# A change to a kernel

A Trainium2 kernel in raw Bass. Each change is traced through the code before it is run; then its result is given, and at the end why.

## The inputs

From the reference program:

~~~python
kernel_name = 'mk_xattn_ffn_d4_seqx_r8_a5e7b9'
~~~

The reference program's inputs, by name, type and shape:

~~~text
x: float32 [4, 256, 256]
ctx_512: float32 [4, 256, 64]
L0_xattn_W_k: float32 [64, 64]
L0_xattn_b_k: float32 [64]
L0_xattn_ln_gamma: float32 [256]
L0_xattn_ln_beta: float32 [256]
L0_ffn_router_weight: float32 [16, 256]
L0_ffn_w_gate: float32 [16, 176, 256]
L0_ffn_w_up: float32 [16, 176, 256]
L0_ffn_w_down: float32 [16, 256, 176]
L0_ffn_ws_gate: float32 [704, 256]
L0_ffn_ws_up: float32 [704, 256]
L0_ffn_ws_down: float32 [256, 704]
L0_ffn_w_shared_gate: float32 [1, 256]
L1_xattn_Wq: float32 [2048, 256]
L1_xattn_w_kc_q: float32 [16, 128, 192]
L1_xattn_w_kc_kv: float32 [16, 128, 64]
L1_xattn_W_qr: float32 [16, 192, 64]
L1_xattn_W_kr: float32 [16, 64, 64]
L1_xattn_Wo: float32 [256, 2048]
L1_ffn_w_gate: float32 [1024, 256]
L1_ffn_w_up: float32 [1024, 256]
L1_ffn_w_down: float32 [256, 1024]
L2_xattn_Wq: float32 [64, 64]
L2_xattn_Wk: float32 [64, 64]
L2_xattn_gamma_raw: float32 []
L2_ffn_router_w: float32 [8, 256]
L2_ffn_down_w: float32 [8, 16, 256]
L2_ffn_up_w: float32 [8, 256, 16]
L3_xattn_Wq: float32 [2048, 256]
L3_xattn_w_kc_q: float32 [16, 128, 192]
L3_xattn_w_kc_kv: float32 [16, 128, 64]
L3_xattn_W_qr: float32 [16, 192, 64]
L3_xattn_W_kr: float32 [16, 64, 64]
L3_xattn_Wo: float32 [256, 2048]
L3_ffn_router_w: float32 [16, 256]
L3_ffn_w_gate: float32 [16, 256, 176]
L3_ffn_w_up: float32 [16, 256, 176]
L3_ffn_w_down: float32 [16, 176, 256]
L3_ffn_sh_gate: float32 [256, 704]
L3_ffn_sh_up: float32 [256, 704]
L3_ffn_sh_down: float32 [704, 256]
L3_ffn_sh_gate_w: float32 [256, 1]
~~~

## The kernel

This version passes the check below. Parts that the changes do not touch are left out, as marked.

~~~python
from contextlib import ExitStack
import numpy as np
import concourse.bass as bass
from concourse import mybir
F32 = mybir.dt.float32
F32R = mybir.dt.float32r
BF16 = mybir.dt.bfloat16
U16 = mybir.dt.uint16
U32 = mybir.dt.uint32
ALU = mybir.AluOpType
ACT = mybir.ActivationFunctionType
AX = mybir.AxisListType
P = 128
B, S, D, C = 4, 256, 256, 64
T = B * S // P
TOK = B * S
KD = D // P
H, HK, CQ, R = 16, 128, 192, 64
# ... lines 19 to 34 left out
        self.eng, self.sem, self.base, self.at, self.trip = eng, sem, 0, 0, 0
# ... lines 36 to 40 left out
        self.base, self.at, self.first, self.per = self.base + self.at - first * per, 0, first, per
# ... lines 42 to 44 left out
        self.base, self.at, self.trip = self.base + (self.first + trips) * self.per, 0, 0
def build(nc, a, out, stages=8):
    ctx = ExitStack()
    with ctx:
        def sb(name, shape, dt=F32):
            return ctx.enter_context(nc.sbuf_tensor(name, shape, dt))
        sems = {}
        def sem(name):
            if name not in sems:
                sems[name] = ctx.enter_context(nc.semaphore(name))
            return sems[name]
        PB = [ctx.enter_context(nc.psum_tensor(f"bank{i}", [P, 512], F32)) for i in range(8)]
        X = sb("X", [P, T, D])
        XN = sb("XN", [P, T, D])
        XT = sb("XT", [P, KD, TOK])
# ... lines 60 to 68 stand in the diff
        epsc = sb("epsc", [P, 2])
        sc8 = sb("sc8", [P, 3, T])
        small = sb("small", [P, 16])
        WB = sb("WB", [P, 3, 2048], BF16)
        WF = sb("WF", [P, 6144])
        RF = sb("RF", [P, 2048])
        PF = sb("PF", [P, 8, D])
        RAW = sb("RAW", [P, 2, 4352])
        iote = sb("iote", [P, E])
        wr01 = sb("wr01", [P, 2, KD * EX])
        wr2 = sb("wr2", [P, KD * E2])
        PH = sb("PH", [P, 10240])
        PR = sb("PR", [P, 9216], F32R)
        XTr = PR[:, 0:4096].rearrange("p (a k n) -> p a k n", a=2, k=KD)
# ... lines 83 to 88 stand in the diff
        wk2 = PH[0:C, 5504:5504 + C]
        n2 = PH[0:C, 5568:5568 + C]
        uT = PH[0:C, 5632:5632 + TOK]
        ctok = PH[:, 6656:7168].rearrange("p (t c) -> p t c", t=T)
        kvdup = PH[:, 7168:8192].rearrange("p (t a c) -> p t a c", t=T, a=2)
        SIM = PH[:, 8192:8192 + T * S].rearrange("p (t s) -> p t s", t=T)
        kvT0 = PH[0:C, 0:TOK]
        kv0 = PH[:, 1024:1024 + T * C].rearrange("p (t c) -> p t c", t=T)
        outT = PH[0:C, 1536:1536 + TOK]
# ... lines 98 to 100 left out
        kt1 = PH[:, 3328:3328 + T * C].rearrange("p (t c) -> p t c", t=T)
        kt2 = PH[:, 3840:3840 + T * C].rearrange("p (t c) -> p t c", t=T)
# ... lines 103 to 113 left out
        idx8 = PH[:, o:o + T * 8].bitcast(U32).rearrange("p (t e) -> p t e", t=T); o += T * 8
        idf = PH[:, o:o + T * 8].rearrange("p (t e) -> p t e", t=T); o += T * 8
        scp = PH[:, o:o + T * 3 * EX // 2].bitcast(BF16).rearrange("p (t c e) -> p t c e", t=T, c=3); o += T * 3 * EX // 2
# ... lines 117 to 129 stand in the diff
        sinq = PH[0:CH, 6144:6656]
        r1 = PH[0:CH, 6656:7680].rearrange("p (q s) -> p q s", q=2)
        r2 = PH[0:CH, 7680:8704].rearrange("p (q s) -> p q s", q=2)
        qr = PH[0:CH, 8704:9728].rearrange("p (q s) -> p q s", q=2)
        W1 = WF[:, :].rearrange("p (k h q) -> p k h q", k=KD, h=H)
        MF = WF[:, 0:2048].rearrange("p (k w) -> p k w", k=KD)
        GF = WF[:, 2048:3072].rearrange("p (h c) -> p h c", h=H)
        RFv = RF[0:CH, :].rearrange("p (h f c) -> p h f c", h=H, f=2)
# ... lines 138 to 146 left out
        XQT = PH[:, 1024:2048].bitcast(BF16).rearrange("p (k n) -> p k n", k=KD)
        qt = PH[:, 2048:4096]
        silq = PH[:, 4096:5120]
        hq = PH[:, 5120:6144]
        hqb = PH[:, 6144:6656].bitcast(BF16)
        hqT = PH[:, 6656:7168].bitcast(BF16)
# ... lines 153 to 162 stand in the diff
        a2T = PH[:, 0:1024]
        FUSED = (6, 5)
        def fused_bank(l, n):
            return PB[4 + n % 4] if l == 0 else PB[6 + n % 2]
        def fuse_copy(l, n, copy):
            src = fused_bank(l, n)
            g, part = divmod(n, FUSED[l])
            if part == 0:
                return copy(RF[0:CH, g * 512:(g + 1) * 512], src[0:CH, :])
            if part == 1:
                return copy(PF[:, 2 * g:2 * g + 2, :], src[:, :].rearrange("p (g d) -> p g d", g=2))
            if l == 0:
                k, q = divmod(part - 2, 2)
                h = 4 * g + 2 * q
                return copy(W1[:, k, h:h + 2, :], src[:, 0:2 * CQ].rearrange("p (h q) -> p h q", h=2))
            if part == 2:
                return copy(GF[:, 4 * g:4 * g + 4, :], src[:, 0:256].rearrange("p (h c) -> p h c", h=4))
            return copy(MF[:, part - 3, g * 256:(g + 1) * 256], src[:, 0:256])
# ... lines 181 to 184 left out
        def _(sp):
            sp.dma_start(X[:, :, :], a["x"].rearrange("b (s p) d -> p (b s) d", p=P)).then_inc(sem("x_loaded"), 16)
            for dst, name in ((ident[:, :], "ident"), (ctxT[0:C, :], "ctxT"), (wkaug, "wkaug"), (wq2, "wq2"), (wk2, "wk2"),
                              (ctok, None), (ropek, "ropek"), (identb[:, :].bitcast(U16), "identb")):
                src = a[name] if name else a["ctx"].rearrange("b (s p) c -> p (b s) c", p=P)
                sp.dma_start(dst, src).then_inc(sem("consts_loaded"), 16)
# ... lines 191 to 196 left out
            def ffn_weights(f):
# ... lines 198 to 202 left out
                with sp.Fori(1, LOOP) as i:
                    for g in range(2):
                        sp.wait_ge(sem("wd_low"), i * 4 + (4 * LOOP * f - 4 + 2 * (g + 1)))
                        sp.dma_start(ring[:, g, :], w[bass.ds(i * 2 + g, 1)].rearrange("g p w -> p (g w)")).then_inc(sem(f"w_full{g}"), 16)
                        sp.wait_ge(sem("spread_done"), i * 8 + (8 * LOOP * f - 8 + 4 * (g + 1)))
                        sp.dma_start(selr[:, g, :].bitcast(U16), sel[:, bass.ds(i * 512 + g * 256, 256)]).then_inc(sem(f"sel_full{g}"), 16)
# ... lines 209 to 240 left out
        def _(pe):
            mm = nc.tensor.matmul
# ... lines 243 to 253 left out
            def context():
                pe.wait_ge(sem("consts_loaded"), 16 * 11)
                pe.wait_ge(sem("ctx_ones"), 1)
                for n in range(2):
                    mm(PB[n][0:C, :], wkaug, ctxT[:, n * 512:(n + 1) * 512], start=True, stop=True).then_inc(sem("kvT_done"), 1)
# ... lines 259 to 261 left out
                mm(PB[3][0:C, 0:C], wq2, wk2, start=True, stop=True).then_inc(sem("n2_done"), 1)
                pe.wait_ge(sem("n2_copied"), 1)
                for n in range(2):
                    mm(PB[4 + n][0:C, :], n2, ctxT[0:C, n * 512:(n + 1) * 512], start=True, stop=True).then_inc(sem("uT_done"), 1)
                pe.wait_ge(sem("kvr_ready"), 1)
                for n in range(2):
                    for q in range(4):
                        t = 4 * n + q
                        last = nc.tensor.transpose(PB[6 + n][:, q * P:(q + 1) * P],
                                                   kvdup[:, t, :, :].rearrange("p a c -> p (a c)"), ident[:, :])
# ... lines 272 to 275 left out
                for t in range(T):
                    b = t // 2
                    last = mm(PB[b][:, (t % 2) * S:(t % 2 + 1) * S], uT[:, t * P:(t + 1) * P], ctxT[0:C, b * S:(b + 1) * S],
                              start=True, stop=True)
                    if t % 2:
# ... lines 281 to 287 stand in the diff
                                  XT[:, k, b * S:(b + 1) * S], start=(k == 0), stop=(k == KD - 1))
                    if b % 2:
                        last.then_inc(sem("l0_out"), 1)
                pe.wait_ge(sem("l0_out_copied"), 2)
                for t in range(T):
                    b = t // 2
                    last = mm(PB[b][:, (t % 2) * S:(t % 2 + 1) * S], outT[:, t * P:(t + 1) * P], kvT0[:, b * S:(b + 1) * S],
# ... lines 295 to 297 left out
            def ffn(f, lnk):
                ln_transposes(lnk)
                pe.wait_ge(sem("router_loaded"), 64)
                wr = wr01[:, f, :].rearrange("p (k e) -> p k e", k=KD)
                for t in range(T):
                    for k in range(KD):
                        last = mm(PB[4][:, t * EX:(t + 1) * EX], XT[:, k, t * P:(t + 1) * P], wr[:, k, :],
                                  start=(k == 0), stop=(k == KD - 1))
                last.then_inc(sem("logits"), 1)
                base = f * 8 * LOOP
                HI_LO = ((0, 0), (0, 1), (1, 0))
# ... lines 309 to 369 left out
            def fuse_step(l, n):
# ... lines 371 to 383 left out
                elif part == 1:
                    for q in range(4):
                        last = mm(dst[(q % 2) * C:(q % 2 + 1) * C, (q // 2) * D:(q // 2 + 1) * D], rKv[:, e, q, :], rWo[:, e, q, :],
                                  start=True, stop=True)
                elif l == 0:
                    k, q2 = divmod(part - 2, 2)
                    for q in range(2):
                        last = mm(dst[:, q * CQ:(q + 1) * CQ], rWq[:, e, 2 * q2 + q, k * P:(k + 1) * P], rKq[:, e, 2 * q2 + q, :],
                                  start=True, stop=True)
                elif part == 2:
                    pe.wait_ge(sem("fuse_copied"), base + 5 * g + 1)
                    for q in range(4):
                        for half in range(2):
                            last = mm(dst[:, q * C:(q + 1) * C], rKqT[:, e, half, q, :], RFv[:, 4 * g + q, half, :],
                                      start=(half == 0), stop=(half == 1))
                else:
                    pe.wait_ge(sem("fuse_copied"), base + 5 * g + 3)
                    k = part - 3
                    for q in range(4):
                        last = mm(dst[:, q * C:(q + 1) * C], rWq[:, e, q, k * P:(k + 1) * P], GF[:, 4 * g + q, :],
                                  start=True, stop=True)
# ... lines 405 to 410 stand in the diff
                def step(b, h):
                    hb, pb = b * H + l * B * H, b * 8 + l * B * 8
                    inside = lambda m: not isinstance(b, int) or 0 <= b * H + m < B * H
# ... lines 414 to 424 stand in the diff
                        last.then_inc(sem("qc_done"), 1)
                    m = h + 4
                    if l == 0 and inside(m):
                        at("rope_read", hb + m)
                        for half in range(2):
                            for k in range(KD):
# ... lines 431 to 496 stand in the diff
                pe.wait_ge(sem("xq_ready"), 1)
                for k in range(KD):
                    for t in range(T):
# ... lines 500 to 503 left out
                def gate_up(t):
# ... lines 505 to 507 left out
                    for m in range(2):
                        for c in range(2):
                            for k in range(KD):
                                last = mm(PB[2 * m + c][:, :], XQT[:, k, t * P:(t + 1) * P], WB[:, m, k * I1 + c * 512:k * I1 + c * 512 + 512],
                                          start=(k == 0), stop=(k == KD - 1))
# ... lines 513 to 582 left out
        def _(dve):
            v = nc.vector
            link = Chain(dve, sem("dve_chain"))
# ... lines 586 to 590 left out
            def normalize(k, lnk):
                for t in range(T):
                    v.bn_stats(st6[:, t, :], X[:, t, :]).then_inc(sem("dve_stats"), 1)
                for t in range(T):
                    dve.wait_ge(sem("dve_stats"), 8 * k + t + 1)
                    last = v.bn_aggr(mv[:, t, :], st6[:, t, :])
# ... lines 597 to 599 left out
                for t in range(T):
                    last = v.tensor_scalar(XN[:, t, :], X[:, t, :], mv[:, t, 0:1], rstd[:, t:t + 1], ALU.subtract, ALU.mult)
# ... lines 602 to 604 left out
                    return link(last)
                for kk in range(KD):
# ... lines 607 to 617 stand in the diff
                k1 = kt1.rearrange("p (b s) c -> p b s c", b=B)
                k2 = kt2.rearrange("p (b s) c -> p b s c", b=B)
# ... lines 620 to 628 stand in the diff
                v.tensor_copy(kv0, PB[2][:, 0:T * C].rearrange("p (t c) -> p t c", t=T)).then_inc(sem("kv_copied"), 1)
# ... lines 630 to 635 stand in the diff
            def l0_attention():
                normalize(0, 0)
                for b in range(B):
                    dve.wait_ge(sem("l0_sim"), b + 1)
                    for s in range(2):
                        v.bn_stats(st6[:, 2 * b + s, :], PB[b][:, s * S:(s + 1) * S]).then_inc(sem("l0_stats"), 1)
                for t in range(T):
                    dve.wait_ge(sem("l0_stats"), t + 1)
                    last = v.bn_aggr(mv[:, t, :], st6[:, t, :])
# ... lines 645 to 647 left out
                for t in range(T):
                    last = v.tensor_scalar(XN[:, t, :], PB[t // 2][:, (t % 2) * S:(t % 2 + 1) * S], mv[:, t, 0:1],
                                           rstd[:, t:t + 1], ALU.subtract, ALU.mult)
                link(last)
                g8 = gam.unsqueeze(1).to_broadcast([P, T, D])
                b8 = bet.unsqueeze(1).to_broadcast([P, T, D])
                link(v.tensor_tensor(XN[:, :, :], XN[:, :, :], g8, ALU.mult))
                link(v.tensor_tensor(XN[:, :, :], XN[:, :, :], b8, ALU.add))
# ... lines 656 to 721 left out
            def ffn(f, stage, lnk):
# ... lines 723 to 759 left out
                for q in range(4):
                    xs = X[:, 2 * q:2 * q + 2, :]
                    last = v.tensor_tensor(xs, xs, PB[4 + q][:, :].rearrange("p (s d) -> p s d", s=2), ALU.add)
                done(last)
            def attention(l, stage_, lnk):
# ... lines 765 to 767 left out
                def at(name, value):
                    if not isinstance(value, int) or value > 0:
                        dve.wait_ge(sem(name), value)
# ... lines 771 to 776 stand in the diff
                        at("rope_done", hb + (m - 1))
                        v.tensor_tensor(r1[:, m % 2, :], PB[0][0:CH, :], cosq, ALU.mult)
                        v.tensor_tensor(r2[:, m % 2, :], PB[0][0:CH, :], sinq, ALU.mult).then_inc(sem("rope_read"), 1)
                    if inside(h):
                        at("score_done", hb + (h + 1))
# ... lines 782 to 806 stand in the diff
                    step(0, h)
# ... lines 808 to 814 stand in the diff
                        w = rF[:, m, :]
                        if part == 0:
                            dve.wait_ge(sem("winv_ready"), 1)
                            v.tensor_scalar(w, w, winv[:, m:m + 1], -1.0, ALU.mult, ALU.max).then_inc(sem("wq_part"), 1)
                        elif part == 1:
                            dve.wait_ge(sem("wq_part"), 2 * m + 1)
                            v.tensor_scalar(w, w, 1.0, RNE, ALU.min, ALU.add).then_inc(sem("wq_part"), 1)
                        else:
                            dve.wait_ge(sem("wq_part"), 2 * m + 2)
                            v.tensor_scalar(WB[:, m, :], w, RNE, None, ALU.subtract).then_inc(sem("wq_ready"), 1)
                dve.wait_ge(sem("y_added"), B * (l + 1))
                done(v.tensor_copy(small[:, 8:9], small[:, 0:1]))
            def quantized():
                normalize(3, None)
                link(v.tensor_reduce(amax, XN[:, :, :], AX.X, ALU.max, apply_absolute_value=True))
                link(v.tensor_scalar(xs8, amax, 1.0 / 127.0, 1e-5, ALU.mult, ALU.add))
                link(v.reciprocal(xr8, xs8))
                for t in range(T):
                    last = v.tensor_scalar(qt[:, t * D:(t + 1) * D], XN[:, t, :], xr8[:, t:t + 1], -128.0, ALU.mult, ALU.max)
                link(last)
                link(v.tensor_scalar(qt, qt, 127.0, RNE, ALU.min, ALU.add))
                v.tensor_scalar(XQ.rearrange("p t d -> p (t d)"), qt, RNE, None, ALU.subtract).then_inc(sem("xq_ready"), 1)
                dve.wait_ge(sem("w_scales"), 1)
                v.tensor_copy(hs[:, 0:1], amax[:, 0:1]).then_inc(sem("q_bank_free"), 1)
                v.tensor_scalar(sg8, xs8, wsum[:, 0:1], None, ALU.mult).then_inc(sem("q_scale"), 1)
# ... lines 840 to 844 left out
                def hidden(t):
# ... lines 846 to 862 left out
                    v.tensor_scalar(hqb, hq, RNE, None, ALU.subtract).then_inc(sem("q_quant"), 1)
                def add(t, before):
# ... lines 865 to 870 left out
                with dve.Fori(1, T) as t:
                    link.enter(t, 1, 5)
                    hidden(t)
                    add(t, 1).then_inc(sem("q_bank_free"), 1)
# ... lines 875 to 887 left out
            def small_experts(lnk):
# ... lines 889 to 894 left out
                v.tensor_tensor(pm[:, :, e8], lg, over(sc8[:, 0, :]), ALU.subtract).then_inc(sem("logits2_shifted"), 1)
# ... lines 896 to 941 left out
        def _(act):
            sc = nc.scalar
            def normalize(k, lnk):
                act.wait_ge(sem("ln_stat"), k + 1)
                sc.activation(rstd[:, :], mv[:, :, 1], ACT.Sqrt, bias=epsc[:, 0:1]).then_inc(sem("ln_std"), 1)
                for kk in range(KD if lnk is not None else 0):
                    act.wait_ge(sem("ln_T"), 4 * lnk + 1 + kk)
                    sc.copy(XT[:, kk, 0:512], PB[kk][:, :]).then_inc(sem("xt_act"), 1)
            def context():
                for n in range(2):
                    act.wait_ge(sem("kvT_done"), n + 1)
# ... lines 953 to 959 stand in the diff
                sc.activation(small[:, 3:4], small[:, 0:1], ACT.Sigmoid)
            def fuse(l, some):
                for n in some:
                    act.wait_ge(sem("fuse_done"), (0, 24)[l] + n + 1)
                    fuse_copy(l, n, sc.copy).then_inc(sem("fuse_copied"), 1)
            def l0_attention():
                normalize(0, 0)
                for n in range(2):
                    act.wait_ge(sem("l0_out"), n + 1)
                    sc.activation(outT[:, n * 512:(n + 1) * 512], PB[4 + n][0:C, :], ACT.Copy, scale=D ** -0.5).then_inc(sem("l0_out_copied"), 1)
                act.wait_ge(sem("l0_stat"), 1)
                sc.activation(rstd[:, :], mv[:, :, 1], ACT.Sqrt, bias=epsc[:, 1:2]).then_inc(sem("l0_std"), 1)
                fuse(0, range(12))
                act.wait_ge(sem("l0_shift"), 1)
                sc.activation(XN[:, :, :], XN[:, :, :], ACT.Exp).then_inc(sem("l0_exp"), 1)
                fuse(0, range(12, 24))
            def ffn(f, stage, lnk):
# ... lines 977 to 980 left out
                for kk in range(KD):
                    for tg in range(2):
                        n5 = slice(tg * 512, tg * 512 + 512)
                        sc.copy(XTr[:, 0, kk, n5], XT[:, kk, n5]).then_inc(sem("xtr_high"), 1)
                def split(i, j, down):
                    n = i * 4 + (j + base // 2)
                    ahead = isinstance(i, int) and i == 0 and j < 2
                    if down:
                        if not ahead:
                            act.wait_ge(sem("down_done"), i * 8 + (2 * j - 2 + base))
                        sc.copy(WDr[:, 0, j % 2, :], ring[:, j // 2 % 2, j % 2 * 768 + 512:j % 2 * 768 + 768]).then_inc(sem("wd_high"), 1)
                    else:
# ... lines 993 to 996 left out
                        sc.copy(WGr[:, 0, j % 2, :], ring[:, j // 2 % 2, j % 2 * 768:j % 2 * 768 + 512]).then_inc(sem("wg_high"), 1)
                def high(i, u):
# ... lines 999 to 1002 left out
                    sc.copy(HTr[:, 0, u % 2, :], tmu[:, u % 2, :]).then_inc(sem("h_high"), 1)
                def unit(i, u):
# ... lines 1005 to 1008 left out
                    sc.activation(sil[:, u % 2, :], PB[u % 2][:, :], ACT.Silu).then_inc(sem("silu_done"), 1)
                    if u % 2 == 0 and not (isinstance(i, int) and i == LOOP - 1 and u == 6):
# ... lines 1011 to 1016 left out
                sc.activation(pr[:, :, :], pm[:, :, :], ACT.Exp).then_inc(sem("logits_exp"), 1)
# ... lines 1018 to 1024 left out
            def attention(l, stage, lnk):
                normalize(stage, lnk)
                def at(name, value):
                    if not isinstance(value, int) or value > 0:
                        act.wait_ge(sem(name), value)
# ... lines 1030 to 1051 stand in the diff
                        m = (h - 9) // 2
                        act.wait_ge(sem("w1ffn_loaded"), 16)
                        sc.activation(WB[:, m, :], rF[:, m, :], ACT.Abs, accum_out=wsum[:, m:m + 1]).then_inc(sem("w_abs"), 1)
# ... lines 1055 to 1061 stand in the diff
                act.wait_ge(sem("xqT_done"), 1)
                sc.copy(XQT[:, 0, :], PB[0][:, :].bitcast(BF16)).then_inc(sem("xqT_copied"), 1)
                act.wait_ge(sem("q_scale"), 1)
                for t in range(T):
                    if t:
                        act.wait_ge(sem("q_h"), t * 2)
                    for c in range(2):
                        act.wait_ge(sem("q_gu"), t * 4 + (c + 1))
                        sc.activation(silq[:, c * 512:(c + 1) * 512], PB[c][:, :], ACT.Silu, scale=sg8[:, t:t + 1]).then_inc(sem("q_silu"), 1)
                    if stages >= 5:
                        fuse(1, FUSE_SHARE[t])
                    if t:
                        act.wait_ge(sem("q_T"), t)
                        sc.copy(hqT, PB[4][:, :].bitcast(BF16)).then_inc(sem("q_Tcopied"), 1)
                act.wait_ge(sem("q_T"), T)
                sc.copy(hqT, PB[4][:, :].bitcast(BF16)).then_inc(sem("q_Tcopied"), 1)
            def small_experts(lnk):
                normalize(5, lnk)
                act.wait_ge(sem("logits2_shifted"), 1)
                sc.activation(pr[:, :, 0:E2], pm[:, :, 0:E2], ACT.Exp).then_inc(sem("logits2_exp"), 1)
# ... lines 1082 to 1086 left out
                sc.copy(a2T[:, 0:512], PB[0][:, :]).then_inc(sem("a2T_copied"), 1)
# ... lines 1088 to 1105 left out
        def _(pool):
            g = nc.gpsimd
            g.memset(neg1[:, :], -1.0).then_inc(sem("neg1_set"), 1)
            def ffn(f):
                base = f * 8 * LOOP
                for n in range(4):
                    kk, n5 = n // 2, slice(n % 2 * 512, n % 2 * 512 + 512)
# ... lines 1113 to 1115 left out
                def split(i, j, down):
# ... lines 1117 to 1120 left out
                    g.tensor_tensor(dst[:, 1, j % 2, :], ring[:, j // 2 % 2, j % 2 * 768 + lo:j % 2 * 768 + hi], dst[:, 0, j % 2, :].bitcast(F32),
                                    ALU.subtract).then_inc(sem(name + "_low"), 1)
# ... lines 1123 to 1132 left out
            def attention(l):
                pool.wait_ge(sem("stage_done"), (2, 6)[l])
                def at(name, value):
                    if not isinstance(value, int) or value > 0:
                        pool.wait_ge(sem(name), value)
                def step(b, h):
                    hb, pb = b * H + l * B * H, b * 8 + l * B * 8
                    inside = lambda m: not isinstance(b, int) or 0 <= b * H + m < B * H
                    m = h + 4
                    if l == 0 and inside(m):
                        at("rope_read", hb + (m + 1))
                        at("qc_done", hb + (m - 1))
                        for half in range(2):
# ... lines 1146 to 1160 stand in the diff
                    weight_scales()
# ... lines 1162 to 1168 stand in the diff
                pool.wait_ge(sem("neg1_set"), 1)
                g.partition_all_reduce(wtot[:, :], wsum[:, :], P, bass.bass_isa.ReduceOp.add).then_inc(sem("pool_chain"), 1)
                pool.wait_ge(sem("pool_chain"), 1)
                g.tensor_scalar(wsum[:, :], wtot[:, :], 1.0 / (D * I1), 1e-5, ALU.mult, ALU.add).then_inc(sem("w_scales"), 1)
                pool.wait_ge(sem("w_scales"), 1)
                g.tensor_tensor(winv[:, :], wsum[:, :], neg1[:, :], ALU.pow).then_inc(sem("winv_ready"), 1)
# ... lines 1175 to 1182 left out
def bf16_of_01(ones):
    return np.where(ones > 0, 0x3F80, 0).astype(np.uint16)
def layouts(i):
    f = lambda n: np.asarray(i[n])
    c = np.ascontiguousarray
    two = lambda w: c(w.reshape(KD, P, w.shape[1]).transpose(1, 0, 2))
# ... lines 1189 to 1253 left out
~~~

## The check

Each version is built for the chip and then run in the instruction-level simulator with its race detector on. The run must end, and the outputs must be finite and agree with the reference within bounds. A version can fail by a data race, a semaphore race, a deadlock, NaN or inf, wrong values, a read of memory that it has not written, or a refusal by the build. The simulator fills memory that was never written with NaN and refuses most reads of bytes that still belong to an earlier tile.

## Change 1, to the kernel above

~~~diff
--- before.py
+++ after.py
@@ -60,9 +60,9 @@
         A = sb("A", [P, T, S])
         ident = sb("ident", [P, P])
         identb = sb("identb", [P, P], BF16)
-        ones = sb("ones", [P, P])
-        kvaug = sb("kvaug", [P, T, C + 1])
-        kvrT = sb("kvrT", [P, TOK])
+        VW = C + 2
+        keys = sb("keys", [P, 2, TOK], F32R)
+        values = sb("values", [P, 2, T, VW], F32R)
         st6 = sb("st6", [P, T, 6])
         mv = sb("mv", [P, T, 2])
         rstd = sb("rstd", [P, T])
@@ -83,6 +83,10 @@
         WGr = PR[:, 4096:6144].rearrange("p (a j w) -> p a j w", a=2, j=2)
         WDr = PR[:, 6144:7168].rearrange("p (a j w) -> p a j w", a=2, j=2)
         HTr = PR[:, 7168:9216].rearrange("p (a q w) -> p a q w", a=2, q=2)
+        Q2 = PR[:, 0:1024].rearrange("p (g s) -> p g s", g=4)
+        PTr = PR[:, 1024:3072].rearrange("p (q a l s) -> p q a l s", q=2, a=2, l=2)
+        CCr = PR[:, 3072:4096].rearrange("p (q a s) -> p q a s", q=2, a=2)
+        PFr = PR[:, 4096:8192].rearrange("p (a g d) -> p a g d", a=2, g=8)
         ctxT = PH[0:C + 1, 4352:4352 + TOK]
         wkaug = PH[0:C + 1, 5376:5376 + C]
         wq2 = PH[0:C, 5440:5440 + C]
@@ -117,13 +121,8 @@
         twork = PH[:, o:o + S]; o += S
         tmax = PH[:, o:o + 8]; o += 8
         assert o <= 8192
-        qcT = PH[:, 0:2048].rearrange("p (g s) -> p g s", g=8)
-        Ex = PH[:, 2048:3072].rearrange("p (q s l) -> p q s l", q=2, s=2)
-        PT = PH[:, 3072:4096].rearrange("p (q l s) -> p q l s", q=2, l=2)
+        Ex = PH[:, 0:2048].rearrange("p (q s l) -> p q s l", q=4, s=2)
         CC = PH[:, 4096:4608].rearrange("p (q s c) -> p q s c", q=2, s=2)
-        CCT = PH[:, 4608:5120].rearrange("p (q s) -> p q s", q=2)
-        kvb = PH[:, 5120:5376]
-        kvab = PH[:, 5376:5506].rearrange("p (l c) -> p l c", l=2)
         nmx = PH[:, 5506:5514].rearrange("p (q s) -> p q s", q=4)
         rin = PH[:, 5514:5522].rearrange("p (q s) -> p q s", q=2)
         cosq = PH[0:CH, 5632:6144]
@@ -153,10 +152,8 @@
         q8 = PH[:, 7168:7232].rearrange("p (c t) -> p c t", c=8)
         amax, xs8, xr8, sg8, su8, ys8 = (q8[:, n, :] for n in range(6))
         hs = PH[:, 7232:7240]
-        wsum = sb("wsum", [P, 3])
-        wtot = sb("wtot", [P, 3])
-        winv = sb("winv", [P, 3])
-        neg1 = sb("neg1", [P, 3])
+        wstat = sb("wstat", [P, 12])
+        wsum, wtot, winv, neg1 = (wstat[:, 3 * n:3 * n + 3] for n in range(4))
         w2d = PH[:, 7296:7552].rearrange("p (k n) -> p k n", k=KD)
         w2u = PH[:, 7552:7808]
         a2 = PH[:, 8832:9856].rearrange("p (t n) -> p t n", t=T)
@@ -281,7 +278,7 @@
                         last.then_inc(sem("sim_done"), 1)
             def l0_attention():
                 ln_transposes(0)
-                pe.wait_ge(sem("kvrT_copied"), 2)
+                pe.wait_ge(sem("keys_low"), 2)
                 for b in range(B):
                     for k in range(KD):
                         last = mm(PB[4 + b // 2][0:C, (b % 2) * S:(b % 2 + 1) * S], kv0[:, 2 * b + k, :],
@@ -405,6 +402,7 @@
                 last.then_inc(sem("fuse_done"), 1)
             def attention(l, lnk):
                 ln_transposes(lnk)
+                HI_LO = ((0, 0), (0, 1), (1, 0))
                 def at(name, value):
                     if not isinstance(value, int) or value > 0:
                         pe.wait_ge(sem(name), value)
@@ -414,11 +412,21 @@
                     def cols(m):
                         bb = b + m // H
                         return slice(bb * S, bb * S + S) if isinstance(b, int) else bass.ds(bb * S, S)
+                    m = h - 2
+                    if inside(m):
+                        at("exp_done", hb + (m + 1))
+                        bank, ago = (PB[3], 1) if l == 0 else (PB[3 + m % 2], 2)
+                        at("pt_low", hb + (m + 1 - ago))
+                        for k in range(2):
+                            for s in range(2):
+                                last = nc.tensor.transpose(bank[:, k * S + s * P:k * S + (s + 1) * P], Ex[:, m % 4, s, k * P:(k + 1) * P],
+                                                           ident[:, :])
+                        last.then_inc(sem("pt_done"), 1)
                     m = h + 2
                     if l == 0 and inside(m):
                         at("rope_done", hb + (m + 1))
                         if m % 2 == 0:
-                            at("qc_copied", pb + m // 2)
+                            at("q_low", pb + m // 2)
                         for half in range(2):
                             last = mm(PB[4][(m % 2) * C:(m % 2 + 1) * C, 0:S], RFv[:, m % H, half, :], qr[:, m % 2, half * S:(half + 1) * S],
                                       start=(half == 0), stop=(half == 1))
@@ -431,66 +439,59 @@
                                 last = mm(PB[0][0:CH, half * S:(half + 1) * S], W1[:, k, m % H, half * CH:(half + 1) * CH], XT[:, k, cols(m)],
                                           start=(k == 0), stop=(k == KD - 1))
                         last.then_inc(sem("qbig_done"), 1)
-                    if l == 1 and h % 2 and inside(h + 1):
-                        m = (h + 1) // 2
-                        at("qc_copied", pb + m)
+                    if l == 1 and h % 2 == 0 and inside(h + 2):
+                        m = (h + 2) // 2
+                        at("q_low", pb + m)
                         for k in range(KD):
-                            last = mm(PB[0][:, 0:S], MF[:, k, (m % 8) * P:(m % 8 + 1) * P], XT[:, k, cols(h + 1)], start=(k == 0), stop=(k == KD - 1))
+                            last = mm(PB[0][:, 0:S], MF[:, k, (m % 8) * P:(m % 8 + 1) * P], XT[:, k, cols(h + 2)], start=(k == 0), stop=(k == KD - 1))
                         last.then_inc(sem("qc_done"), 1)
                     if inside(h):
-                        at("qc_copied", pb + (h // 2 + 1))
+                        at("q_low", pb + (h // 2 + 1))
                         at("exp_done", hb + (h - 1))
-                        if h % H == 0:
-                            pe.wait_ge(sem("keys_ready"), b + (l * B + 1))
-                        rows = slice((h % 2) * C, (h % 2 + 1) * C)
                         for s in range(2):
-                            last = mm(PB[1 + h % 2][:, s * S:(s + 1) * S], qcT[rows, h // 2 % 8, s * P:(s + 1) * P], kvb[rows, :],
-                                      start=True, stop=True)
+                            for y in range(2):
+                                last = mm(PB[1 + h % 2][:, s * S:(s + 1) * S], Q2[:, h % 4, s * P:(s + 1) * P], keys[:, y, cols(h)],
+                                          start=(y == 0), stop=(y == 1))
                         last.then_inc(sem("score_done"), 1)
-                    m = h - 1
+                    m = h - 3
                     if inside(m):
-                        at("exp_done", hb + (m + 1))
-                        at("pt_copied", hb + m)
-                        for k in range(2):
-                            for s in range(2):
-                                last = nc.tensor.transpose(PB[3][:, k * S + s * P:k * S + (s + 1) * P], Ex[:, m % 2, s, k * P:(k + 1) * P],
-                                                           ident[:, :])
-                        last.then_inc(sem("pt_done"), 1)
-                    m = h - 2
-                    if inside(m):
-                        at("pt_copied", hb + (m + 1))
+                        at("pt_low", hb + (m + 1))
                         if m % 2 == 0:
                             at("cc_done", pb + m // 2)
-                        if m % H == 0:
-                            pe.wait_ge(sem("values_ready"), b + (l * B + 1))
                         for s in range(2):
-                            o = ((m % 2) * 2 + s) * (C + 1)
+                            o = ((m % 2) * 2 + s) * VW
                             for k in range(2):
-                                last = mm(PB[5][:, o:o + C + 1], PT[:, m % 2, k, s * P:(s + 1) * P], kvab[:, k, :],
-                                          start=(k == 0), stop=(k == 1))
+                                tile = (b + m // H) * 2 + k
+                                tile = slice(tile, tile + 1) if isinstance(b, int) else bass.ds(tile, 1)
+                                for x, y in HI_LO:
+                                    last = mm(PB[5][:, o:o + VW], PTr[:, m % 2, x, k, s * P:(s + 1) * P],
+                                              values[:, y, tile, :].rearrange("p t c -> p (t c)"),
+                                              start=(k == 0 and x + y == 0), stop=(k == 1 and x == 1))
                         last.then_inc(sem("pv_done"), 1)
-                    if h % 2 == 0 and inside(h - 4):
-                        m = (h - 4) // 2
+                    if h % 2 and inside(h - 5):
+                        m = (h - 5) // 2
                         at("cc_done", pb + (m + 1))
-                        at("cct_copied", pb + m)
+                        at("cct_low", pb + m)
                         for s in range(2):
                             last = nc.tensor.transpose(PB[6][:, s * P:(s + 1) * P], CC[:, m % 2, s, :], ident[:, :])
                         last.then_inc(sem("cct_done"), 1)
-                    if h % 2 and inside(h - 5):
-                        m = (h - 5) // 2
-                        at("cct_copied", pb + (m + 1))
+                    if h % 2 == 0 and inside(h - 6):
+                        m = (h - 6) // 2
+                        at("cct_low", pb + (m + 1))
                         if m == 0:
                             at("y_added", b + l * B)
+                            at("pf_low", l + 1)
                         for s in range(2):
-                            last = mm(PB[7][:, s * D:(s + 1) * D], CCT[:, m % 2, s * P:(s + 1) * P], PF[:, m % 8, :],
-                                      start=(m % 8 == 0 and s == 0), stop=False, skip_group_check=True)
+                            for x, y in HI_LO:
+                                last = mm(PB[7][:, s * D:(s + 1) * D], CCr[:, m % 2, x, s * P:(s + 1) * P], PFr[:, y, m % 8, :],
+                                          start=(m % 8 == 0 and s == 0 and x + y == 0), stop=False, skip_group_check=True)
                         last.then_inc(sem("y_done"), 1)
                 for h in range(-4, H):
                     step(0, h)
                 with pe.Fori(1, B - 1) as b:
                     for h in range(H):
                         step(b, h)
-                for h in range(H + 4):
+                for h in range(H + 5):
                     step(B - 1, h)
             def quantized():
                 xqT = [PB[k][:, :].bitcast(BF16) for k in range(KD)]
@@ -607,11 +608,14 @@
                     dve.wait_ge(sem("ln_T"), 4 * lnk + 3 + kk)
                     v.tensor_copy(XT[:, kk, 512:1024], PB[2 + kk][:, :]).then_inc(sem("xt_dve"), 1)
             def context():
-                v.memset(ones[:, :], 1.0).then_inc(sem("dve_chain"), 1); link.at += 1
                 v.memset(epsc[:, 0:1], 1e-5).then_inc(sem("eps_set"), 1)
                 v.memset(epsc[:, 1:2], 1e-6).then_inc(sem("eps_set"), 1)
                 v.memset(ctxT[C:C + 1, :], 1.0).then_inc(sem("ctx_ones"), 1)
-                v.memset(kvaug[:, :, C:C + 1], 1.0)
+                v.memset(st6[:, :, 0:1], 1.0)
+                link(v.memset(st6[:, :, 1:2], 0.0))
+                v.tensor_copy(values[:, 0, :, C:VW], st6[:, :, 0:2])
+                v.tensor_copy(values[:, 1, :, C], st6[:, :, 1])
+                link(v.tensor_copy(values[:, 1, :, C + 1], st6[:, :, 1]))
                 dve.wait_ge(sem("consts_loaded"), 16 * 11)
                 bc = lambda ap: ap.unsqueeze(1).to_broadcast([P, B, 2, ap.shape[-1]])
                 c4 = ctok[:, :, :].rearrange("p (b s) c -> p b s c", b=B)
@@ -620,9 +624,11 @@
                 v.tensor_tensor(k1, c4, bc(ropek[:, 0, :, :]), ALU.mult)
                 v.tensor_tensor(k2[:, :, :, 0:32], c4[:, :, :, 32:64], bc(ropek[:, 1, :, 0:32]), ALU.mult)
                 link(v.tensor_tensor(k2[:, :, :, 32:64], c4[:, :, :, 0:32], bc(ropek[:, 1, :, 32:64]), ALU.mult))
-                v.tensor_tensor(kvaug[:, :, 0:C], kt1, kt2, ALU.add)
                 v.tensor_tensor(kvdup[:, :, 0, :], kt1, kt2, ALU.add)
                 v.tensor_tensor(kvdup[:, :, 1, :], kt1, kt2, ALU.add).then_inc(sem("kvr_ready"), 1)
+                dve.wait_ge(sem("kvr_ready"), 1)
+                link(v.tensor_copy(values[:, 0, :, 0:C], kvdup[:, :, 0, :]))
+                v.tensor_tensor(values[:, 1, :, 0:C], kvdup[:, :, 0, :], values[:, 0, :, 0:C].bitcast(F32), ALU.subtract)
                 dve.wait_ge(sem("n2_done"), 1)
                 v.tensor_copy(n2, PB[3][0:C, 0:C]).then_inc(sem("n2_copied"), 1)
                 dve.wait_ge(sem("kv_done"), 1)
@@ -630,6 +636,10 @@
                 for n in range(2):
                     dve.wait_ge(sem("uT_done"), n + 1)
                     v.tensor_copy(uT[:, n * 512:(n + 1) * 512], PB[4 + n][0:C, :]).then_inc(sem("uT_copied"), 1)
+                for n in range(2):
+                    n5 = slice(n * 512, n * 512 + 512)
+                    dve.wait_ge(sem("keys_high"), n + 1)
+                    v.tensor_tensor(keys[:, 1, n5], PB[6 + n][:, :], keys[:, 0, n5].bitcast(F32), ALU.subtract).then_inc(sem("keys_low"), 1)
                 for b in range(B):
                     dve.wait_ge(sem("sim_done"), b + 1)
                     v.tensor_copy(SIM[:, 2 * b:2 * b + 2, :], PB[b][:, :].rearrange("p (s l) -> p s l", s=2)).then_inc(sem("sim_copied"), 1)
@@ -771,6 +781,12 @@
                 def step(b, h):
                     hb, pb = b * H + l * B * H, b * 8 + l * B * 8
                     inside = lambda m: not isinstance(b, int) or 0 <= b * H + m < B * H
+                    m = h - 2
+                    if inside(m):
+                        at("pt_high", hb + (m + 1))
+                        bank = PB[3] if l == 0 else PB[3 + m % 2]
+                        v.tensor_tensor(PTr[:, m % 2, 1, :, :], bank[:, :].rearrange("p (l s) -> p l s", l=2), PTr[:, m % 2, 0, :, :].bitcast(F32),
+                                        ALU.subtract).then_inc(sem("pt_low"), 1)
                     m = h + 4
                     if l == 0 and inside(m):
                         at("qbig_done", hb + (m + 1))
@@ -782,25 +798,29 @@
                         at("exp_done", hb + (h - 3))
                         v.tensor_reduce(nmx[:, h % 4, :], PB[1 + h % 2][:, :].rearrange("p (s l) -> p s l", s=2), AX.X, ALU.max,
                                         negate=True).then_inc(sem("max_done"), 1)
-                    m = h - 1
-                    if inside(m):
-                        at("pt_done", hb + (m + 1))
-                        at("pv_done", hb + (m - 1))
-                        v.tensor_copy(PT[:, m % 2, :, :], PB[3][:, :].rearrange("p (l s) -> p l s", l=2)).then_inc(sem("pt_copied"), 1)
-                    if h % 2 and inside(h - 3):
-                        m = (h - 3) // 2
+                    ahead = 1 + l
+                    if (h + ahead) % 2 == 0 and inside(h + ahead):
+                        m = (h + ahead) // 2
+                        at("q_high", pb + (m + 1))
+                        src = PB[4] if l == 0 else PB[0]
+                        for e in range(2):
+                            own, other = slice(e * C, e * C + C), slice((1 - e) * C, (1 - e) * C + C)
+                            last = v.tensor_tensor(Q2[other, 2 * m % 4 + e, :], src[own, 0:S], Q2[own, 2 * m % 4 + e, :].bitcast(F32), ALU.subtract)
+                        last.then_inc(sem("q_low"), 1)
+                    if h % 2 == 0 and inside(h - 4):
+                        m = (h - 4) // 2
                         at("pv_done", hb + (2 * m + 2))
                         at("cct_done", pb + (m - 1))
-                        o4 = PB[5][:, 0:4 * (C + 1)].rearrange("p (q c) -> p q c", q=4)
+                        o4 = PB[5][:, 0:4 * VW].rearrange("p (q c) -> p q c", q=4)
                         v.reciprocal(rin[:, m % 2, :], o4[:, :, C]).then_inc(sem("rin_done"), 1)
                         dve.wait_ge(sem("rin_done"), pb + (m + 1))
                         v.tensor_tensor(CC[:, m % 2, :, :].rearrange("p s (h c) -> p h s c", h=2),
                                         o4[:, :, 0:C].rearrange("p (h s) c -> p h s c", h=2),
                                         rin[:, m % 2, :].rearrange("p (h s) -> p h s", h=2).unsqueeze(3).to_broadcast([P, 2, 2, C]),
                                         ALU.mult).then_inc(sem("cc_done"), 1)
-                    if (h - 4) % H == 0 and inside(h - 5):
-                        bb = b + (h - 5) // H
-                        at("y_done", pb + 8 * ((h - 4) // H))
+                    if (h - 5) % H == 0 and inside(h - 6):
+                        bb = b + (h - 6) // H
+                        at("y_done", pb + 8 * ((h - 5) // H))
                         xs = X[:, 2 * bb:2 * bb + 2, :] if isinstance(b, int) else X[:, bass.ds(bb * 2, 2), :]
                         v.tensor_tensor(xs, xs, PB[7][:, :].rearrange("p (s d) -> p s d", s=2), ALU.add).then_inc(sem("y_added"), 1)
                 for h in range(-4, H):
@@ -808,7 +828,7 @@
                 with dve.Fori(1, B - 1) as b:
                     for h in range(H):
                         step(b, h)
-                for h in range(H + 5):
+                for h in range(H + 6):
                     step(B - 1, h)
                     if l == 0 and stages >= 4 and 2 <= h < 11:
                         m, part = divmod(h - 2, 3)
@@ -953,7 +973,7 @@
                     sc.copy(kvT0[:, n * 512:(n + 1) * 512], PB[n][0:C, :]).then_inc(sem("kvT_copied"), 1)
                 for n in range(2):
                     act.wait_ge(sem("kvrT_done"), n + 1)
-                    sc.copy(kvrT[:, n * 512:(n + 1) * 512], PB[6 + n][:, :]).then_inc(sem("kvrT_copied"), 1)
+                    sc.copy(keys[:, 0, n * 512:(n + 1) * 512], PB[6 + n][:, :]).then_inc(sem("keys_high"), 1)
                 act.wait_ge(sem("sim_copied"), 4)
                 sc.activation(A[:, :, :], SIM[:, :, :], ACT.Sigmoid, scale=1.0 / 16.0).then_inc(sem("sim_sigmoid"), 1)
                 act.wait_ge(sem("consts_loaded"), 16 * 11)
@@ -1030,22 +1050,35 @@
                 def step(b, h):
                     hb, pb = b * H + l * B * H, b * 8 + l * B * 8
                     inside = lambda m: not isinstance(b, int) or 0 <= b * H + m < B * H
-                    if h % 2 and inside(h + 1):
-                        m = (h + 1) // 2
+                    m = h - 2
+                    if inside(m):
+                        at("pt_done", hb + (m + 1))
+                        at("pv_done", hb + (m - 1))
+                        bank = PB[3] if l == 0 else PB[3 + m % 2]
+                        sc.copy(PTr[:, m % 2, 0, :, :], bank[:, :].rearrange("p (l s) -> p l s", l=2)).then_inc(sem("pt_high"), 1)
+                    ahead = 1 + l
+                    if (h + ahead) % 2 == 0 and inside(h + ahead):
+                        m = (h + ahead) // 2
                         at("qc_done", (hb + (2 * m + 2)) if l == 0 else (pb + (m + 1 + B * 8)))
+                        at("score_done", hb + (2 * m - 2))
                         src = PB[4] if l == 0 else PB[0]
-                        sc.copy(qcT[:, m % 8, :], src[:, 0:S]).then_inc(sem("qc_copied"), 1)
+                        for e in range(2):
+                            own = slice(e * C, e * C + C)
+                            last = sc.copy(Q2[own, 2 * m % 4 + e, :], src[own, 0:S])
+                        last.then_inc(sem("q_high"), 1)
                     if inside(h):
                         at("max_done", hb + (h + 1))
-                        at("pt_done", hb + (h - 1))
+                        at("pt_done", hb + (h - 3))
                         for s in range(2):
-                            last = sc.activation(Ex[:, h % 2, s, :], PB[1 + h % 2][:, s * S:(s + 1) * S], ACT.Exp, bias=nmx[:, h % 4, s:s + 1])
+                            last = sc.activation(Ex[:, h % 4, s, :], PB[1 + h % 2][:, s * S:(s + 1) * S], ACT.Exp, bias=nmx[:, h % 4, s:s + 1])
                         last.then_inc(sem("exp_done"), 1)
-                    if h % 2 == 0 and inside(h - 4):
-                        m = (h - 4) // 2
+                    if h % 2 and inside(h - 5):
+                        m = (h - 5) // 2
                         at("cct_done", pb + (m + 1))
                         at("y_done", pb + (m - 1))
-                        sc.copy(CCT[:, m % 2, :], PB[6][:, 0:S]).then_inc(sem("cct_copied"), 1)
+                        sc.copy(CCr[:, m % 2, 0, :], PB[6][:, 0:S]).then_inc(sem("cct_high"), 1)
+                for n in range(2):
+                    sc.copy(PFr[:, 0, 4 * n:4 * n + 4, :], PF[:, 4 * n:4 * n + 4, :]).then_inc(sem("pf_high"), 1)
                 for h in range(-4, H):
                     step(0, h)
                     if l == 0 and stages >= 4 and h in (9, 11, 13):
@@ -1055,7 +1088,7 @@
                 with act.Fori(1, B - 1) as b:
                     for h in range(H):
                         step(b, h)
-                for h in range(H + 4):
+                for h in range(H + 5):
                     step(B - 1, h)
             def quantized():
                 normalize(3, None)
@@ -1146,15 +1179,16 @@
                             lo, hi = slice(half * S, half * S + S), slice((1 - half) * S, (1 - half) * S + S)
                             last = g.tensor_tensor(qr[:, m % 2, lo], r1[:, m % 2, lo], r2[:, m % 2, hi], ALU.add)
                         last.then_inc(sem("rope_done"), 1)
-                    if h == -1 or h == H - 1 and inside(H):
-                        bb = b + (h + 1) // H
-                        at("score_done", hb + (h + 1))
-                        g.tensor_copy(kvb, kvrT[:, bb * S:bb * S + S] if isinstance(b, int) else kvrT[:, bass.ds(bb * S, S)])\
-                            .then_inc(sem("keys_ready"), 1)
-                    if h == 1:
-                        at("pv_done", hb)
-                        g.tensor_copy(kvab, kvaug[:, 2 * b:2 * b + 2, :] if isinstance(b, int) else kvaug[:, bass.ds(b * 2, 2), :])\
-                            .then_inc(sem("values_ready"), 1)
+                    if h % 2 and inside(h - 5):
+                        m = (h - 5) // 2
+                        at("cct_high", pb + (m + 1))
+                        g.tensor_tensor(CCr[:, m % 2, 1, :], PB[6][:, 0:S], CCr[:, m % 2, 0, :].bitcast(F32), ALU.subtract)\
+                            .then_inc(sem("cct_low"), 1)
+                for n in range(2):
+                    n4 = slice(4 * n, 4 * n + 4)
+                    pool.wait_ge(sem("pf_high"), 2 * l + n + 1)
+                    last = g.tensor_tensor(PFr[:, 1, n4, :], PF[:, n4, :], PFr[:, 0, n4, :].bitcast(F32), ALU.subtract)
+                last.then_inc(sem("pf_low"), 1)
                 for h in range(-4, H):
                     step(0, h)
                 if l == 0 and stages >= 4:
@@ -1162,7 +1196,7 @@
                 with pool.Fori(1, B - 1) as b:
                     for h in range(H):
                         step(b, h)
-                for h in range(H):
+                for h in range(H + 5):
                     step(B - 1, h)
             def weight_scales():
                 pool.wait_ge(sem("w_abs"), 3)
~~~

### Trace

**Step 1. The diff, hunk by hunk.**
- Tensors: `ones`, `kvaug`, `kvrT` go; `keys` [P,2,1024] and `values` [P,2,8,66] come, both F32R.
- Views of `PR`: `Q2` 0:1024, `PTr` 1024:3072, `CCr` 3072:4096, `PFr` 4096:8192.
- Views of `PH`: `qcT`, `PT`, `CCT`, `kvb`, `kvab` go; `Ex` moves to 0:2048 with four slots.
- `wsum`, `wtot`, `winv`, `neg1` become slices of `wstat`.
- PE: waits `keys_low`, `pt_low`, `q_low`, `cct_low`, `pf_low`; high/low matmuls; banks 3 and 4 for P transposes at l=1; lags grow by one or two.
- DVE: builds `values` and `keys` low; writes low halves of `PTr`, `Q2`; lags shift.
- ACT: writes high halves and `PFr` high.
- Pool: key/value copies go; `CCr` low and `PFr` low come; tail becomes H+5.

**Step 2. Space.** Large tensors in bytes per partition: X, XN, XT, A, RF, PF 49152; WB 12288; WF 24576; RAW 34816; PH 40960; PR 36864; ident and identb 768; keys 8192; values 4224. That is 211840. Adding st6 192, mv 64, rstd 32, epsc 8, sc8 96, small 64 and wstat 48 gives 212344 against about 212,800. About 460 bytes remain for `iote`, `wr01`, `wr2`, whose E, EX and E2 are in left-out lines. The total cannot be finished. It is tight, and an overflow would be a build refusal; nothing is decided from it.

**Step 3. The views of PR.** 1024 = 4·256; 2048 = 2·2·2·256; 1024 = 2·2·256; 4096 = 2·8·256. The ranges are disjoint and end at 8192 of 9216. They overlay `XTr`, `WGr`, `WDr`, `HTr` of the ffn phase. Pool enters attention with `pool.wait_ge(sem("stage_done"), (2, 6)[l])`, and ACT and PE enter through the layer norm. The order of every earlier reader sits partly in left-out lines.

**Step 4. values and keys.** Are all bytes written? `st6[:, :, 0:1]` is 1 and `1:2` is 0, ordered by `link`. Columns 64 and 65 of high become 1, 0 and of low become 0, 0. Columns 0:64 of high are a copy of `kvdup` after `kvr_ready`, linked; low is the difference. `keys` high comes from ACT on banks 6 and 7, and low after `keys_high` n+1. PE holds at `keys_low` 2 before layer 0's attention. The low `values` write carries no increment of its own, but several later increments of the same DVE stand between it and the first PV product. Its slices are 66 wide, and four make 264 columns of bank 5, inside 512.

**Step 5. Score chain, l=0.** At PE step h=1, `qc` for head 3 precedes the score of head 1, which wants `q_low` ≥ 1. Pair 0 was produced at h=-1, since ahead=1. ACT at h=1 takes pair 1: `qc_done` ≥ 4, met by head 3; `score_done` ≥ 2m-2 = 0. DVE first reduces head 1's score, then subtracts after `q_high` ≥ 2. The score of head 2 then finds `q_low` ≥ 2. No cycle. A middle trip, pair 4 into slots 0 and 1, waits `score_done` ≥ 6, which includes heads 0 and 1, the slots' previous readers. That closes.

At l=1, step h=0 issues pair 1 after `q_low` ≥ 1 relative to pb; pair 0 came at h=-2. Bank 0 is therefore free before reuse.

**Step 6. Is the crosswise Q2 write sound?** For e=0, high lies in rows 0:64 and low in 64:128. `keys` repeats the key in both halves because `kvdup` is doubled. The 128-row contraction sums high and low against the same key. The inputs are one PSUM and one SBUF operand, legal for VectorE.

**Step 7. P chain.** PE transposes head h-2 into bank 3 after `exp_done` ≥ h-1 and `pt_low` ≥ h-2 at l=0, so the bank was read by ACT and then DVE before being overwritten. DVE waits `pt_high`, so the two readers of that bank do not overlap. `Ex` slot reuse at head 4 waits `pt_done` ≥ h-3 = 1, head 0's transpose. `PTr` slot m%2 waits `pv_done` ≥ m-1. At l=1 bank 4 is free, since only l=0 uses it for q.

**Step 8. Context chain timing.** For m=0: DVE writes `CC` at h=4 after `pv_done` ≥ 2 (head 1's product is PE step 4). PE transposes at h=5, ACT copies at h=5, Pool subtracts at h=5 after `cct_high` ≥ 1, PE multiplies at h=6 after `cct_low` ≥ 1 and `pf_low`. In the final image pair 7 multiplies at h=20, within H+5, and DVE adds at h=21, within H+6. Counts agree.

**Step 9. Which engine does the `CCr` subtraction, and from where?** The hunk sits in Pool's `step`, where `g = nc.gpsimd`:
`g.tensor_tensor(CCr[:, m % 2, 1, :], PB[6][:, 0:S], CCr[:, m % 2, 0, :].bitcast(F32), ALU.subtract)`.
`PB[6]` is made by `nc.psum_tensor("bank6", [P, 512], F32)`. The operand is thus PSUM read by GpSimd. The Trainium skill's PSUM page states that GpSimd has no PSUM port and that any such op with a PSUM operand fails the BIR verifier. Could the line be skipped? It is emitted on `h % 2 and inside(h - 5)`: at b=0, h=5 this is true, and again in the loop and the tail, for both layers. No stage flag stands in that guard.

**Step 10. The other Pool additions.** `PFr` low reads `PF` and `PFr`, both SBUF, after `pf_high` 2l+n+1 (1, 2, then 3, 4). Legal. The printed Pool lines of the earlier code work on SBUF tensors, `r1`, `r2`, `qr`, `kvrT`, `kvaug` among them; the change brings in the PSUM read.

**Step 11. Weighing.** Handshakes traced above balance, so no hang or race is found in the printed lines. The Pool read of bank 6 is certain on every schedule and is met when the kernel is built, before any simulated value. The forecast is a refusal for an illegal operand; the tight space would point to the same class.

Verdict before the run: the build refuses it (chance of passing: 4 in 100).

### Result

The version was refused by the build.

~~~text
ValueError: I-10507 (InstTensorTensor): ins[0], tensor 'bank6', is in PSUM, which the Pool engine (nc.gpsimd) cannot read or write, and the compiler refuses it. Issue this instruction on nc.vector or nc.scalar, or give it a tensor in SBUF
  line 1138, in build: @block.gpsimd
  line 1212, in _: attention(0)
  line 1193, in attention: step(0, h)
  line 1185, in step: g.tensor_tensor(CCr[:, m % 2, 1, :], PB[6][:, 0:S], CCr[:, m % 2, 0, :].bitcast(F32), ALU.subtract)\
~~~

## Why change 1 failed

Another version passed the same check. Against the failing version (the hunks that bear on the fault; 4 others are left out):

~~~diff
--- before.py
+++ after.py
@@ -123,6 +123,7 @@
         assert o <= 8192
         Ex = PH[:, 0:2048].rearrange("p (q s l) -> p q s l", q=4, s=2)
         CC = PH[:, 4096:4608].rearrange("p (q s c) -> p q s c", q=2, s=2)
+        CCT = PH[:, 4608:5120].rearrange("p (q s) -> p q s", q=2)
         nmx = PH[:, 5506:5514].rearrange("p (q s) -> p q s", q=4)
         rin = PH[:, 5514:5522].rearrange("p (q s) -> p q s", q=2)
         cosq = PH[0:CH, 5632:6144]
@@ -1075,8 +1076,10 @@
                     if h % 2 and inside(h - 5):
                         m = (h - 5) // 2
                         at("cct_done", pb + (m + 1))
+                        at("cct_low", pb + (m - 1))
                         at("y_done", pb + (m - 1))
-                        sc.copy(CCr[:, m % 2, 0, :], PB[6][:, 0:S]).then_inc(sem("cct_high"), 1)
+                        sc.copy(CCT[:, m % 2, :], PB[6][:, 0:S])
+                        sc.copy(CCr[:, m % 2, 0, :], PB[6][:, 0:S]).then_inc(sem("cct_copied"), 1)
                 for n in range(2):
                     sc.copy(PFr[:, 0, 4 * n:4 * n + 4, :], PF[:, 4 * n:4 * n + 4, :]).then_inc(sem("pf_high"), 1)
                 for h in range(-4, H):
@@ -1181,8 +1184,8 @@
                         last.then_inc(sem("rope_done"), 1)
                     if h % 2 and inside(h - 5):
                         m = (h - 5) // 2
-                        at("cct_high", pb + (m + 1))
-                        g.tensor_tensor(CCr[:, m % 2, 1, :], PB[6][:, 0:S], CCr[:, m % 2, 0, :].bitcast(F32), ALU.subtract)\
+                        at("cct_copied", pb + (m + 1))
+                        g.tensor_tensor(CCr[:, m % 2, 1, :], CCT[:, m % 2, :], CCr[:, m % 2, 0, :].bitcast(F32), ALU.subtract)\
                             .then_inc(sem("cct_low"), 1)
                 for n in range(2):
                     n4 = slice(4 * n, 4 * n + 4)
~~~

The new Pool hunk subtracts straight out of PSUM: `g.tensor_tensor(CCr[:, m % 2, 1, :], PB[6][:, 0:S], CCr[:, m % 2, 0, :].bitcast(F32), ALU.subtract)`, with `g = nc.gpsimd` and `PB` made by `nc.psum_tensor(f"bank{i}", ...)`.

The guard `h % 2 and inside(h - 5)` is first true in the run `for h in range(-4, H): step(0, h)` at h = 5, where m = 0. The build refuses there, naming `ins[0], tensor 'bank6'`, by way of `attention(0)` and `step(0, h)`. The rule is in the message and in the Trainium skill's PSUM page: GpSimd has no PSUM access, and such an operand fails the verifier. No semaphore value or timing enters.

In the kernel before the change only ACT read that bank's transposed context, by `sc.copy(CCT[:, m % 2, :], PB[6][:, 0:S])`.

The repair restores `CCT` in `PH`, lets ACT copy bank 6 into it and into the high half of `CCr`, and gives Pool `CCT[:, m % 2, :]`. Pool waits `cct_copied`; ACT gains `at("cct_low", pb + (m - 1))`, so a `CCT` slot is not overwritten before Pool has read it. This is a cure: the Pool operand now lies in SBUF.

On a chip. The build refuses this version, so no program exists and nothing reaches a chip.

The trace in hindsight. The forecast was right. Step 9 decided it: it matched engine `g` with `PB[6]`, named the same instruction as the message, and found that the guard holds at b = 0, h = 5.

Step 5 is false: "which includes heads 0 and 1, the slots' previous readers". Pair 4 takes slots 0 and 1; pair 2 used them last, so the previous readers are heads 4 and 5. The wait `score_done` ≥ 6 covers those too, so the closing stands.

Step 1's "lags grow by one or two" is loose: each PE lag that the diff moves grows by one.

Step 2's 212344 recounts correctly; whether about 460 bytes suffice rests on left-out E, EX and E2. Step 3 leans on left-out lines. The printed hunks of the repair add no tensor allocation and the repair passed, which speaks against a space fault; 4 hunks are not shown. The trace named no second fault.

To carry over. When a change moves a high/low subtraction onto `nc.gpsimd`, check the memory of every operand of that instruction; a tensor from `nc.psum_tensor` must first be copied to SBUF by ScalarE or VectorE, or the subtraction issued on `nc.vector` instead.
